# A change to a kernel

A Trainium2 kernel in raw Bass. Each change is traced through the code before it is run; then its result is given, and at the end why.

## The inputs

The reference program's inputs, by name, type and shape:

~~~text
L0_attn_a_x: float32 [8, 512, 256]
L0_attn_a_W_in: float32 [1024, 256]
L0_attn_a_conv_w: float32 [512, 4]
L0_attn_a_conv_b: float32 [512]
L0_attn_a_W_x: float32 [96, 512]
L0_attn_a_W_dt: float32 [512, 64]
L0_attn_a_b_dt: float32 [512]
L0_attn_a_A_log: float32 [512, 16]
L0_attn_a_Dp: float32 [512]
L0_attn_a_W_out: float32 [256, 512]
L0_attn_b_q_w: float32 [256, 256]
L0_attn_b_k_w: float32 [256, 256]
L0_attn_b_v_w: float32 [256, 256]
L0_attn_b_conv_q_w: float32 [256, 4]
L0_attn_b_conv_k_w: float32 [256, 4]
L0_attn_b_conv_v_w: float32 [256, 4]
L0_attn_b_b_w: float32 [256, 8]
L0_attn_b_mix_w: float32 [256, 8]
L0_attn_b_mix_b: float32 [8]
L0_attn_b_mix_bias: float32 [8]
L0_attn_b_o_norm_w: float32 [32]
L0_attn_b_o_w: float32 [256, 256]
L0_ffn_gate_w: float32 [32, 256]
L0_ffn_gate_b: float32 [32]
L0_ffn_w1: float32 [32, 257, 1024]
L0_ffn_w2: float32 [32, 1025, 256]
~~~

## The kernel

This version passes the check below. Parts that the changes do not touch are left out, as marked.

~~~python
from contextlib import ExitStack
import concourse.bass as bass
from concourse import mybir
ALU = mybir.AluOpType
ACT = mybir.ActivationFunctionType
F32 = mybir.dt.float32
AX_X = mybir.AxisListType.X
ds = bass.ds
P = 128
B, L, D = 8, 512, 256
ST = L // P
KD = D // P
BANK = 512
# ... lines 14 to 20 left out
E, HID, TOP = 32, 1024, 8
EG, EQ = 4, 32
NG = E // EG
GP = NG // 2
QB = 4
HALVES = B // QB
MH = HID // P
class Mem:
    def __init__(self, nc, ctx):
        self.nc, self.ctx, self.sems = nc, ctx, []
    def sb(self, name, *shape):
        return self.ctx.enter_context(self.nc.sbuf_tensor(name, list(shape), F32))
    def sem(self, name):
        self.sems.append(self.nc.alloc_semaphore(name))
        return self.sems[-1]
    def end_phase(self):
        self.nc.clear_and_free_semaphores(self.sems)
        self.nc.all_engine_barrier()
class Chain:
    def __init__(self, eng, sem, base):
        self.eng, self.sem, self.base, self.n = eng, sem, base, 0
    def step(self, ins):
        self.n += 1
        ins.then_inc(self.sem, 1)
    def wait(self, passed=None):
        self.eng.wait_ge(self.sem, self.base + self.n)
        if passed:
            self.eng.sem_inc(passed, 1)
def free_bcast(ap, axis, n):
    shape = list(ap.shape)
    shape.insert(axis, n)
    return ap.unsqueeze(axis).to_broadcast(shape)
class NormSems:
    def __init__(self, m, tag):
        self.stats, self.turn, self.mv, self.std, self.rstd, self.xln = (
            m.sem(f"{tag}_{s}") for s in ("ln_stats", "ln_turn", "ln_mean_var", "ln_std", "ln_rstd", "ln_done"))
class NormBufs:
    def __init__(self, m, tag):
        self.stats = m.sb(f"{tag}_bn_stats", P, ST, 6)
        self.mv = m.sb(f"{tag}_mean_var", P, ST, 2)
        self.std = m.sb(f"{tag}_std", P, ST)
        self.rstd = m.sb(f"{tag}_rstd", P, ST)
def norm_vector(nc, dve, b, x, out, nb, ns):
    for st in range(ST):
        nc.vector.bn_stats(nb.stats[:, st, :], x[:, st, :]).then_inc(ns.stats, 1)
    carried_wait(dve, ns.turn, (ns.stats, ST * (b + 1)))
    for st in range(ST):
        nc.vector.bn_aggr(nb.mv[:, st, :], nb.stats[:, st, :]).then_inc(ns.mv, 1)
    dve.wait_ge(ns.std, b + 1)
    nc.vector.reciprocal(nb.rstd[:, :], nb.std[:, :]).then_inc(ns.rstd, 1)
    dve.wait_ge(ns.rstd, b + 1)
    for st in range(ST):
        nc.vector.tensor_scalar(out[:, st, :], x[:, st, :], nb.mv[:, st, 0:1], nb.rstd[:, st:st + 1],
                                ALU.subtract, ALU.mult).then_inc(ns.xln, 1)
def norm_scalar(nc, act, b, nb, ns, eps):
    act.wait_ge(ns.mv, ST * (b + 1))
    nc.scalar.activation(nb.std[:, :], nb.mv[:, :, 1], ACT.Sqrt, bias=eps[:, :]).then_inc(ns.std, 1)
def transpose_tiles(nc, xln, ident, banks, done):
    for kt in range(KD):
        for st in range(ST):
            ins = nc.tensor.transpose(banks[kt][:, st * P:(st + 1) * P], xln[:, st, kt * P:(kt + 1) * P], ident[:, :])
        ins.then_inc(done, 1)
def carried_wait(eng, passed, *waits):
    for sem, value in waits:
        if not isinstance(value, int) or value > 0:
            eng.wait_ge(sem, value)
    eng.sem_inc(passed, 1)
def token_major(x_dram, b):
    if isinstance(b, int):
        return x_dram[b].rearrange("(s p) d -> p s d", p=P)
    return x_dram[ds(b, 1), :, :].rearrange("o (s p) d -> p (o s) d", p=P)
class Weights:
    def __init__(self, m, tag, w1, w2):
# ... lines 94 to 104 stand in the diff
    NJ = P // 32
    NG4 = NS // NJ
    CB = P // 32
    RING = 5
    CHUNKS = 3
    QPB = DT * NG4
    NQ = B * QPB
    NK = 2 * NQ
    def by_pool(k):
        return k % 2 == 1 and (k // 2) % 4 != 3
    pool_upto, n_pool = [], 0
    for k in range(NK):
        n_pool += by_pool(k)
        pool_upto.append(n_pool)
    vector_upto = [k + 1 - pool_upto[k] for k in range(NK)]
    ZBANK = (0, 1, 1, 0)
    DBANK = (1, 0, 1, 0)
    with ExitStack() as ctx:
        m = Mem(nc, ctx)
        w_in = m.sb("w_in", P, KD, 2 * DI)
        w_x = m.sb("w_x", P, DT, RK + 2 * NS)
        w_dt = m.sb("w_dt", RK, DI)
        w_out = m.sb("w_out", P, DT, D)
        conv_w = m.sb("conv_w", P, DT, KC)
        conv_b = m.sb("conv_b", P, DT)
        b_dt = m.sb("b_dt", P, DT)
        dp = m.sb("dp", P, DT)
        a_log = m.sb("a_log", P, DT * CB, NS)
        a_neg = m.sb("a_neg", P, DT * CB, NG4)
        dp_diag = m.sb("dp_diag", P, DT, P)
        sel = m.sb("sel", P, 32)
        zeros = m.sb("zeros", P, 2)
        x = m.sb("x_mamba", P, ST, D)
        x_res = m.sb("x_res", P, ST, D)
        bn = m.sb("bn_stats", P, ST, 6)
        mv = m.sb("mean_var", P, ST, 2)
        lnv = m.sb("ln_var", P, ST)
        rstd = m.sb("rstd", P, ST)
        nmr = m.sb("neg_mean_rstd", P, ST)
        xt = m.sb("xt", P, KD, L)
        xpad = [m.sb(f"xpad{i}", P, KC - 1 + L) for i in range(2)]
        zs = [m.sb(f"z_silu{i}", P, DT, L) for i in range(2)]
        xc = [m.sb(f"x_conv{i}", P, DT, L) for i in range(2)]
        dbc = m.sb("dbc", RK + 2 * NS, L)
        delta = m.sb("delta", P, DT, L)
        dx = m.sb("delta_x", P, DT, L)
        delta_rep = [m.sb(f"delta_rep{i}", P, CB, L) for i in range(CHUNKS)]
        dx_rep = [m.sb(f"dx_rep{i}", P, CB, L) for i in range(CHUNKS)]
        b_rep = [m.sb(f"b_rep{i}", P, NG4, L) for i in range(2)]
        c_rep = [m.sb(f"c_rep{i}", P, NG4, L) for i in range(2)]
        ring = [m.sb(f"state{i}", P, CB, L) for i in range(RING)]
        S = {k: m.sem("ma_" + k) for k in (
            "params_loaded", "w_in_loaded", "conv_loaded", "proj_loaded", "a_exp", "a_ready", "dp_diag", "sel_ready", "pads_zero", "x_loaded", "res_loaded",
            "ln_stats", "ln_mv", "ln_var", "ln_rstd", "ln_shift", "ln_done", "xt_psum", "xt_ready", "xp_psum", "xp_read",
            "conv_step", "conv_done", "xc_ready", "z_psum", "z_read", "dbc_psum", "dbc_ready", "bc_stored",
            "b_loaded0", "b_loaded1", "c_loaded0", "c_loaded1", "delta_psum", "soft_abs", "soft_exp", "soft_ln", "delta_ready", "dx_ready",
            "d_stored0", "d_stored1", "d_stored2", "d_stored3", "delta_loaded0", "delta_loaded1", "delta_loaded2",
            "dx_loaded0", "dx_loaded1", "dx_loaded2", "decay_ready", "bx_ready", "scan_done", "hc_vector", "hc_pool",
            "sum_done", "y_gated", "out_psum", "out_added", "x_stored")}
        N_PARAMS = 2 + NJ
        def xbank(b, t):
            return mbank[t % 2] if b else banks[4 + t]
        def dbank(b, t):
            return mbank[DBANK[t]] if b else banks[4 + t]
        def half(k):
            return k // 32, k // 8 % 4, k // 2 % 4, k % 2
        def decay_bank(k):
            return banks.whole[:, 4 + 2 * (k % 2):6 + 2 * (k % 2), :]
        with nc.Block() as block:
            @block.sync
            def _(sp):
                def load_x(b):
                    if b:
                        sp.wait_ge(S["xt_psum"], KD * b)
                    sp.dma_start(x[:, :, :], token_major(x_in, b)).then_inc(S["x_loaded"], 16)
# ... lines 180 to 182 left out
                def load_replicated(b, which):
                    rep, name = ((b_rep, "b"), (c_rep, "c"))[which]
                    for j in range(NJ):
                        rows = scratch[b, which * NS + j:(which + 1) * NS:NJ, :]
# ... lines 187 to 201 left out
                def load_chunk(b, t):
# ... lines 203 to 207 left out
                    for dst, src, sem in ((delta_rep, delta_dram, "delta_loaded"), (dx_rep, dx_dram, "dx_loaded")):
                        blocks = src[b, t * P:(t + 1) * P, :].rearrange("(c d) l -> d c l", d=32)
                        for j in range(NJ):
                            sp.dma_start(dst[u % CHUNKS][32 * j:32 * j + 32, :, :], blocks).then_inc(
                                S[f"{sem}{u % CHUNKS}"], 16)
                def load_residual(b):
                    if b:
                        sp.wait_ge(S["x_stored"], 16 * b)
                    sp.dma_start(x_res[:, :, :], token_major(x_in, b)).then_inc(S["res_loaded"], 16)
                def store_x(b):
                    sp.wait_ge(S["out_added"], 2 * b + 2)
                    sp.dma_start(token_major(x_out, b), x_res[:, :, :]).then_inc(S["x_stored"], 16)
# ... lines 220 to 265 left out
                sp.wait_ge(S["x_stored"], 16 * B)
# ... lines 267 to 311 left out
            def _(act):
                def norm_root(b):
# ... lines 314 to 316 left out
                    nc.scalar.activation(rstd[:, :], lnv[:, :], ACT.Exp, scale=-0.5).then_inc(S["ln_rstd"], 1)
                def norm_apply(b):
                    act.wait_ge(S["ln_shift"], b + 1)
                    for st in range(ST):
                        ins = nc.scalar.activation(x[:, st, :], x[:, st, :], ACT.Identity, bias=nmr[:, st:st + 1],
                                                   scale=rstd[:, st:st + 1])
                    ins.then_inc(S["ln_done"], 1)
                def xt_copies(b):
                    for kt in range(KD):
                        act.wait_ge(S["xt_psum"], KD * b + kt + 1)
                        nc.scalar.copy(xt[:, kt, :], mbank[kt][:, :]).then_inc(S["xt_ready"], 1)
                def last_tap(b, t):
# ... lines 329 to 332 left out
                    nc.scalar.copy(xpad[t % 2][:, KC - 1:], bank[:, :])
# ... lines 334 to 346 left out
                def copy_dbc(b):
# ... lines 348 to 350 left out
                    nc.scalar.copy(dbc[:, :], mbank[0][0:RK + 2 * NS, :]).then_inc(S["dbc_ready"], 1)
# ... lines 352 to 367 left out
                def half_decay(k):
# ... lines 369 to 379 left out
                    if k < 2 or not by_pool(k - 2):
                        nc.scalar.copy(dec[:, :, 0], zeros[:, :])
# ... lines 382 to 446 left out
            def _(dve):
# ... lines 448 to 454 left out
                def norm_shift(b):
                    dve.wait_ge(S["ln_rstd"], b + 1)
                    nc.vector.scalar_tensor_tensor(nmr[:, :], mv[:, :, 0], -1.0, rstd[:, :], ALU.mult,
# ... lines 458 to 505 left out
                nc.vector.tensor_reduce(sel[:, :], ident[:, :].rearrange("p (j d) -> p d j", d=32), AX_X,
                                        ALU.add).then_inc(S["sel_ready"], 1)
# ... lines 508 to 548 left out
            def _(pe):
# ... lines 550 to 639 left out
                pe.wait_ge(S["sel_ready"], 1)
# ... lines 641 to 646 left out
                        project_out(n - 2)
                    if n < B:
                        if i == 2:
                            project_x(n, 0)
                            project_x(n, 1)
                        if i == 4:
                            project_x(n, 2)
                            project_x(n, 3)
                        if i == 6:
                            project_z(n, 0)
                            project_z(n, 1)
                        if i == 7:
                            project_dbc(n)
                        if i == 8:
                            project_delta(n, 0)
                            project_delta(n, 1)
                        if i == 10:
                            project_delta(n, 2)
                            project_delta(n, 3)
                        if i == 12:
                            project_z(n, 2)
                            project_z(n, 3)
                project_out(B - 1)
        m.end_phase()
def moe_phase(nc, banks, consts, x_in, x_out, prm, tag):
    ident, eps = consts["ident"], consts["eps"]
    with ExitStack() as ctx:
        m = Mem(nc, ctx)
        weights = Weights(m, tag, prm["w1"], prm["w2"])
        gate = m.sb(f"{tag}_gate", P, KD, E)
        gate_b = m.sb(f"{tag}_gate_b", P, 1)
        b2 = m.sb(f"{tag}_b2", P, D)
        x = m.sb(f"{tag}_x", P, B, ST, D)
        xt = [m.sb(f"{tag}_xt{i}", P, KD, L) for i in range(2)]
        stats = m.sb(f"{tag}_bn_stats", P, B * ST, 6)
        mv = m.sb(f"{tag}_mean_var", P, B * ST, 2)
        lnv = m.sb(f"{tag}_ln_var", P, B * ST)
        rstd = m.sb(f"{tag}_rstd", P, B * ST)
        std = m.sb(f"{tag}_std", P, B * ST)
        probs = [m.sb(f"{tag}_probs{i}", P, L) for i in range(HALVES)]
        nmax = [m.sb(f"{tag}_nmax{i}", P, 1) for i in range(HALVES)]
        total = [m.sb(f"{tag}_total{i}", P, 1) for i in range(HALVES)]
        inv = [m.sb(f"{tag}_inv{i}", P, 1) for i in range(HALVES)]
        top = [m.sb(f"{tag}_top{i}", P, TOP) for i in range(HALVES)]
        rest = [m.sb(f"{tag}_rest{i}", P, L) for i in range(HALVES)]
        route = m.sb(f"{tag}_route", P, HALVES, L)
        route_t = m.sb(f"{tag}_route_t", P, ST, P)
        mrg = m.sb(f"{tag}_merged_e", P, D)
        merged = m.sb(f"{tag}_merged", P, KD, E, B)
        mg = [m.sb(f"{tag}_merged_g{s}", P, KD, EG, EQ) for s in range(2)]
        b1 = [m.sb(f"{tag}_b1_{s}", P, HID) for s in range(2)]
        hid = xt[0][:, :, :].rearrange("p k l -> p (k l)")
        hid_t = xt[1][:, :, :].rearrange("p k l -> p (k l)").rearrange("p (k c) -> p k c", c=P)
        o_sb = [mrg, m.sb(f"{tag}_o1", P, D)]
        sel = m.sb(f"{tag}_sel", P, NG, HALVES, P)
        o_all = rest[0][:, :].rearrange("p (h d) -> p h d", d=D)
        S = {k: m.sem(f"{tag}_{k}") for k in (
            "gate_loaded", "gate_b_loaded", "b2_loaded", "zeroed", "stats", "mv", "ln_var", "rstd", "std", "xln", "xt_psum",
# ... lines 705 to 711 stand in the diff
        with nc.Block() as block:
            @block.sync
            def _(sp):
                for b in range(B):
                    sp.dma_start(x[:, b, :, :], token_major(x_in, b)).then_inc(x_loaded[b], 16)
                for s in range(2):
# ... lines 718 to 749 stand in the diff
                    rows = slice(j * EQ, (j + 1) * EQ)
# ... lines 751 to 756 stand in the diff
            @block.scalar
            def _(act):
                act.dma_start(gate[:, :, :], prm["gate_wT"].rearrange("(k p) e -> p k e", p=P)).then_inc(S["gate_loaded"], 16)
                for q in range(QB):
                    act.dma_start(gate_b[q * E:(q + 1) * E, :], prm["gate_b"].unsqueeze(1)).then_inc(S["gate_b_loaded"], 16)
                nc.scalar.preload_act_table_set("natural_log_exp_and_others")
                def root(b):
                    cols = slice(b * ST, (b + 1) * ST)
                    act.wait_ge(S["mv"], ST * (b + 1))
                    nc.scalar.activation(lnv[:, cols], mv[:, cols, 1], ACT.Ln, bias=eps[:, :]).then_inc(S["ln_var"], 1)
                    act.wait_ge(S["ln_var"], b + 1)
                    nc.scalar.activation(rstd[:, cols], lnv[:, cols], ACT.Exp, scale=-0.5).then_inc(S["rstd"], 1)
                def transposed(b):
                    for kt in range(KD):
                        act.wait_ge(S["xt_psum"], b * KD + kt + 1)
                        if b >= 2:
                            act.wait_ge(S["logit_psum"], b - 1)
                        nc.scalar.copy(xt[b % 2][:, kt, :], banks[2 * (b % 2) + kt][:, :]).then_inc(S["xt_ready"], 1)
                def exponential(half):
                    act.wait_ge(S[f"soft{half}"], 2)
                    nc.scalar.activation(probs[half][:, :], probs[half][:, :], ACT.Exp, bias=nmax[half][:, :],
                                         accum_out=total[half][:, :]).then_inc(S["exp_done"], 1)
                def restore(tiles):
                    act.wait_ge(S["std"], 1)
                    for t in tiles:
                        act.wait_ge(S["mrg_psum"], t // (QB * ST) + 1)
                        tile = x[:, t // ST, t % ST, :]
                        nc.scalar.activation(tile, tile, ACT.Identity, bias=mv[:, t, 0:1], scale=std[:, t:t + 1]).then_inc(
                            S["x_again"], 1)
                for b in range(B):
                    root(b)
                    if b:
                        transposed(b - 1)
# ... lines 790 to 795 stand in the diff
                    act.wait_ge(S["pre_ready"], n + 1)
                    nc.scalar.activation(hid, hid, ACT.Gelu).then_inc(S["gelu_ready"], 1)
                    act.wait_ge(S["ht_psum"], 2 * n + 2)
                    nc.scalar.copy(hid_t[:, MH // 2:, :].rearrange("p k c -> p (k c)"), banks[5][:, :]).then_inc(
# ... lines 800 to 805 stand in the diff
                    dve.wait_ge(x_loaded[b], 16)
                    for t in range(b * ST, (b + 1) * ST):
                        nc.vector.bn_stats(stats[:, t, :], x[:, b, t % ST, :]).then_inc(S["stats"], 1)
                    dve.wait_ge(S["stats"], ST * (b + 1))
                    for t in range(b * ST, (b + 1) * ST):
                        nc.vector.bn_aggr(mv[:, t, :], stats[:, t, :]).then_inc(S["mv"], 1)
                def normalise(b):
                    dve.wait_ge(S["rstd"], b + 1)
                    for t in range(b * ST, (b + 1) * ST):
                        tile = x[:, b, t % ST, :]
                        nc.vector.tensor_scalar(tile, tile, mv[:, t, 0:1], rstd[:, t:t + 1], ALU.subtract,
                                                ALU.mult).then_inc(S["xln"], 1)
                def logits_and_maximum(half):
                    ch = Chain(dve, S[f"soft{half}"], 0)
                    dve.wait_ge(S["logit_psum"], QB * (half + 1))
                    ch.step(nc.vector.tensor_scalar(probs[half][:, :], logit_bank[half][:, :], gate_b[:, :], None, ALU.add))
                    ch.wait()
                    ch.step(nc.vector.tensor_reduce(nmax[half][:, :], probs[half][:, :], AX_X, ALU.max, negate=True))
                def choose(half):
                    ch = Chain(dve, S[f"soft{half}"], 2)
                    dve.wait_ge(S["exp_done"], half + 1)
                    ch.step(nc.vector.reciprocal(inv[half][:, :], total[half][:, :]))
                    ch.wait()
                    ch.step(nc.vector.tensor_scalar(probs[half][:, :], probs[half][:, :], inv[half][:, :], None, ALU.mult))
                    ch.wait()
                    ch.step(nc.vector.max(top[half][:, :], probs[half][:, :]))
                    ch.wait()
                    ch.step(nc.vector.match_replace(rest[half][:, :], top[half][:, :], probs[half][:, :], 0.0))
                    ch.wait()
# ... lines 835 to 840 stand in the diff
                    dve.wait_ge(S["mrg_psum"], half + 1)
                    nc.vector.tensor_copy(mrg[:, :], banks[6][:, 0:D]).then_inc(S["mrg_ready"], 1)
                    dve.wait_ge(S["merged_psum"], half + 1)
                    for t in range(KD):
                        nc.vector.tensor_copy(
                            merged[:, t, :, half * QB:(half + 1) * QB],
                            banks[7][:, t * P:(t + 1) * P].rearrange("p (q e) -> p e q", q=QB)).then_inc(S["merged_ready"], 1)
                statistics(0)
                for b in range(B):
                    if b + 1 < B:
                        statistics(b + 1)
                    if b == 1:
                        dve.wait_ge(S["gate_b_loaded"], 16 * QB)
                    normalise(b)
                    if b == B - 2:
# ... lines 856 to 865 stand in the diff
                    s = n % 2
                    if n >= 2:
                        dve.wait_ge(S["h_psum"], n - 1)
                    for t in range(KD):
                        ins = nc.vector.tensor_copy(mg[s][:, t, :, 0:B], merged[:, t, n * EG:(n + 1) * EG, :])
                    ins.then_inc(S["mg_ready"], 1)
                    dve.wait_ge(S["h_psum"], n + 1)
                    dve.wait_ge(S[f"b1_loaded{s}"], 16 * EG * (n // 2 + 1))
                    if n:
                        dve.wait_ge(S["gelu_ready"], n)
                        dve.wait_ge(S["ht_psum"], 2 * n)
                    for c in range(2):
                        ins = nc.vector.tensor_tensor(hid[:, c * BANK:(c + 1) * BANK], banks[2 * s + c][:, :],
                                                      b1[s][:, c * BANK:(c + 1) * BANK], ALU.add)
                    ins.then_inc(S["pre_ready"], 1)
                    dve.wait_ge(S["ht_psum"], 2 * n + 1)
                    nc.vector.tensor_copy(hid_t[:, 0:MH // 2, :].rearrange("p k c -> p (k c)"), banks[4][:, :]).then_inc(
                        S["ht_ready"], 1)
# ... lines 884 to 889 stand in the diff
                nc.vector.tensor_tensor(o_all[:, :, :], banks[7][:, :].rearrange("p (h d) -> p h d", d=D),
                                        free_bcast(b2[:, :], 1, HALVES), ALU.add).then_inc(S["o_all_ready"], 1)
                dve.wait_ge(S["x_again"], TILES)
                for half in range(HALVES):
                    for c in range(2):
                        dve.wait_ge(S["y_psum"], 2 * half + c + 1)
                        for q in range(QB):
                            pair = x[:, half * QB + q, 2 * c:2 * c + 2, :].rearrange("p s d -> p (s d)")
                            nc.vector.tensor_tensor(pair, pair, banks[2 * q + c][:, :], ALU.add).then_inc(S["y_added"], 1)
            @block.tensor
            def _(pe):
                def turn(b):
                    pe.wait_ge(S["xln"], ST * (b + 1))
                    if b >= 2:
                        pe.wait_ge(S["xt_ready"], KD * (b - 1))
                    transpose_tiles(nc, x[:, b, :, :], ident, banks[2 * (b % 2):2 * (b % 2) + 2], S["xt_psum"])
                def logits(b):
                    half, q = b // QB, b % QB
                    pe.wait_ge(S["xt_ready"], KD * (b + 1))
                    for k in range(KD):
                        ins = nc.tensor.matmul(logit_bank[half][q * E:(q + 1) * E, :], gate[:, k, :], xt[b % 2][:, k, :],
                                               start=(k == 0), stop=(k == KD - 1))
                    ins.then_inc(S["logit_psum"], 1)
                def place(n):
                    pe.wait_ge(S["o_ready"], n + 1)
                    for half in range(HALVES):
                        ins = nc.tensor.matmul(banks[7][:, half * D:(half + 1) * D], sel[:, n, half, :], o_sb[n % 2][:, :],
                                               start=(n == 0 and half == 0), stop=(n == NG - 1), skip_group_check=True)
                    ins.then_inc(S["o_placed"], 1)
                turn(0)
                pe.wait_ge(S["gate_loaded"], 16)
                for b in range(B):
                    if b + 1 < B:
                        turn(b + 1)
                    logits(b)
                for half in range(HALVES):
                    pe.wait_ge(S["route_ready"], half + 1)
                    for st in range(ST):
                        ins = nc.tensor.transpose(banks[5][:, st * P:(st + 1) * P], route[:, half, st * P:(st + 1) * P], ident[:, :])
                    ins.then_inc(S["route_t_psum"], 1)
                    pe.wait_ge(S["route_t_ready"], half + 1)
                    for st in range(ST):
                        for q in range(QB):
                            ins = nc.tensor.matmul(banks[6][q * E:(q + 1) * E, 0:D], route_t[:, st, q * E:(q + 1) * E],
                                                   x[:, half * QB + q, st, :], start=(st == 0), stop=(st == ST - 1))
# ... lines 935 to 940 stand in the diff
                pe.wait_ge(S["merged_ready"], KD * HALVES)
                pe.wait_ge(S["sel_ready"], 1 + EG)
                for n in range(NG):
                    s = n % 2
                    pe.wait_ge(S["mg_ready"], n + 1)
                    pe.wait_ge(weights.loaded[s][0], 16 * (n // 2) + 16)
                    if n >= 2:
                        pe.wait_ge(S["pre_ready"], n - 1)
                    for c in range(2):
                        for t in range(KD):
                            for j in range(EG):
                                ins = nc.tensor.matmul(banks[2 * s + c][j * EQ:(j + 1) * EQ, :], mg[s][:, t, j, :],
                                                       weights.w1[s][:, j, t, c * BANK:(c + 1) * BANK],
                                                       start=(t == 0), stop=(t == KD - 1))
                    ins.then_inc(S["h_psum"], 1)
                    if n:
                        place(n - 1)
                    pe.wait_ge(S["gelu_ready"], n + 1)
                    if n:
                        pe.wait_ge(S["ht_ready"], 2 * n)
                    for k in range(MH):
                        ins = nc.tensor.transpose(banks[4 + k // (MH // 2)][:, k % (MH // 2) * P:(k % (MH // 2) + 1) * P],
# ... lines 963 to 975 stand in the diff
                for half in range(HALVES):
                    for c in range(2):
                        if half:
                            pe.wait_ge(S["y_added"], QB * (c + 1))
                        for st in range(2 * c, 2 * c + 2):
                            for q in range(QB):
                                rows = slice(q * E, (q + 1) * E)
                                ins = nc.tensor.matmul(banks[2 * q + c][:, (st % 2) * D:(st % 2 + 1) * D],
                                                       route[rows, half, st * P:(st + 1) * P], o_all[rows, half, :],
                                                       start=True, stop=True)
                        ins.then_inc(S["y_psum"], 1)
        m.end_phase()
def delta_phase(nc, banks, consts, x_in, x_out, prm, n_scratch, t_scratch):
    ident, eps = consts["ident"], consts["eps"]
    NT = 3 * KD
    NP = 4
    TAU = ST
    GROUPS = B // NP
    NU = GROUPS * TAU
    SPG = TAU * CT
    NSTEP = GROUPS * SPG
    COPIES = 3
    SLOTS = 4 * CT
    ORDER = (2, 3, 0, 1, 4, 5)
    HC = C // 2
    QC = HC // 2
    u_bank, o_bank, fbank = banks[0], banks[1], banks[6:8]
    s_bank = lambda p: banks[2 + p]
    def with_state(k):
        return k + 1 - (k // SPG + 1)
    def leaving_state(k):
        return k + 1 - (k + 1) // SPG
    with ExitStack() as ctx:
        m_ = Mem(nc, ctx)
        w_qkv = m_.sb("w_qkv", P, KD, 3 * D)
        w_gates = m_.sb("w_gates", P, KD, C)
        w_o = m_.sb("w_o", P, KD, D)
        conv_w = m_.sb("conv_w_qkv", P, NT, KC)
        gate_bias = m_.sb("gate_bias", 64, 2)
        gate_bias_sum = m_.sb("gate_bias_sum", 64, 1)
        o_norm = m_.sb("o_norm", P, 1)
        eps_l2 = m_.sb("eps_l2", P, 1)
        neg_strict = m_.sb("neg_strict", P, C)
        upper = m_.sb("upper", P, C)
        neg_ident = m_.sb("neg_ident", P, P)
        head_sel = m_.sb("head_sel", P, 2 * KD, C)
        x = m_.sb("x_delta", P, CT, D)
        x_res = m_.sb("x_res_delta", P, CT, D)
        bn = m_.sb("bn_stats_delta", P, CT, 6)
        mv = m_.sb("mean_var_delta", P, CT, 2)
        lnv = m_.sb("ln_var_delta", P, CT)
        rstd = m_.sb("rstd_delta", P, CT)
        nmr = m_.sb("neg_mean_rstd_delta", P, CT)
        xt = m_.sb("xt_delta", P, KD, L)
        xpad = m_.sb("xpad_qkv", P, NT, NP, KC - 1 + P)
        raw = m_.sb("conv_qkv", P, NT, NP, P)
        feats = [m_.sb(f"feat{i}", P, 2 * KD, CT, P) for i in range(COPIES)]
        v_feat = m_.sb("v_feat", P, KD, CT, P)
# ... lines 1034 to 1066 left out
        S = {k: m_.sem("de_" + k) for k in (
            "qkv_loaded", "conv_loaded", "gates_loaded", "out_loaded", "zeroed", "neg_ident", "masks", "bias_ready", "w_o_ready", "lane_init", "x_loaded", "ln_stats", "ln_mv",
# ... lines 1069 to 1072 left out
            "t_loaded0", "t_loaded1", "t_scaled", "vn_psum", "x_chunk", "y_ready", "u_psum", "u_ready", "s_psum", "s_ready", "s_ready_act", "o_psum", "o_read",
            "o_added", "o_sq", "o_ms", "o_ln", "o_r", "o_scaled", "ot_psum", "ot_ready", "res_loaded", "out_psum",
            "out_added", "x_stored")}
# ... lines 1076 to 1112 left out
        def state_blocks(g):
            rows = slice(g * DK, (g + 1) * DK)
            return (banks.whole[rows, 2:2 + NP, 0:KD * DK].rearrange("r p (h e) -> r p h e", e=DK), state[rows, :, :, rows])
# ... lines 1116 to 1119 left out
        with nc.Block() as block:
            @block.sync
            def _(sp):
# ... lines 1123 to 1132 left out
                def iteration(conv, front, solve, chain, tail):
                    if tail is not None:
                        if tail:
                            sp.wait_ge(S["x_stored"], 64 * tail)
# ... lines 1137 to 1140 left out
                        for p in range(NP):
                            sp.dma_start(unit_rows(x_out, tail, p), x_res[32 * p:32 * p + 32, :, :]).then_inc(
                                S["x_stored"], 16)
# ... lines 1144 to 1170 left out
                sp.wait_ge(S["x_stored"], 64 * NU)
            @block.gpsimd
            def _(pool):
                nc.gpsimd.memset(w_gates[:, :, :], 0.0).then_inc(S["zeroed"], 1)
                nc.gpsimd.memset(gate_bias[:, :], 0.0).then_inc(S["zeroed"], 1)
                nc.gpsimd.memset(head_sel[:, :, :], 0.0).then_inc(S["zeroed"], 1)
# ... lines 1177 to 1183 left out
                pool.wait_ge(S["zeroed"], 3)
# ... lines 1185 to 1198 left out
                def solve_below(s, part):
                    ch = Chain(pool, S["solve_pool"], SOLVE_POOL * s + STEPS * part)
                    if s or part:
                        ch.wait()
                    if part == 0:
# ... lines 1204 to 1269 left out
            def _(act):
                def last_tap(w, j):
# ... lines 1272 to 1277 left out
                    nc.scalar.copy(xpad[:, t, :, KC - 1:], bank[:, :].rearrange("c (p l) -> c p l", p=NP))
# ... lines 1279 to 1285 left out
                def iteration(conv, front, solve, chain, tail):
                    a, f, c = conv, front, chain
                    for m in range(SLOTS):
                        n, phase = m // 4, m % 4
                        if chain is not None:
                            k = CT * c + n
                            if phase == 0 and k % SPG:
                                act.wait_ge(S["x_chunk"], with_state(k))
                                nc.scalar.copy(y[:, :], u_bank[:, 0:D]).then_inc(S["y_ready"], 1)
# ... lines 1295 to 1298 left out
                            if phase == 2 and k % SPG != SPG - 1:
                                act.wait_ge(S["s_psum"], leaving_state(k))
                                for g in (2, 3):
                                    blocks, place = state_blocks(g)
                                    ins = nc.scalar.copy(place, blocks)
# ... lines 1304 to 1317 left out
                        if conv is not None and m == 4:
# ... lines 1319 to 1321 left out
                            nc.scalar.activation(rstd[:, :], lnv[:, :], ACT.Exp, scale=-0.5).then_inc(S["ln_rstd"], 1)
                        if tail is not None and m == 5:
                            for kt in range(KD):
                                act.wait_ge(S["ot_psum"], KD * tail + kt + 1)
                                nc.scalar.copy(ot[:, kt, :], fbank[kt][:, :]).then_inc(S["ot_ready"], 1)
# ... lines 1327 to 1336 left out
                        if conv is not None and m == 7:
                            act.wait_ge(S["ln_shift"], a + 1)
                            for n_ in range(CT):
                                ins = nc.scalar.activation(x[:, n_, :], x[:, n_, :], ACT.Identity, bias=nmr[:, n_:n_ + 1],
                                                           scale=rstd[:, n_:n_ + 1])
# ... lines 1342 to 1367 left out
                        if conv is not None and m == 10:
                            if a:
                                act.wait_ge(S["stat_psum"], a)
                            for kt in range(KD):
                                act.wait_ge(S["xt_psum"], KD * a + kt + 1)
                                nc.scalar.copy(xt[:, kt, :].rearrange("c (p n i) -> c p n i", n=CT, p=NP),
                                               by_batch(fbank[kt])).then_inc(S["xt_ready"], 1)
                        if front is not None and m == 11:
                            for n_ in range(CT):
                                act.wait_ge(S["tok_psum"], CT * f + n_ + 1)
                                nc.scalar.copy(toks[f % COPIES][:, n_, :], fbank[n_ % 2][:, :]).then_inc(S["tok_ready"], 1)
# ... lines 1379 to 1386 left out
                act.wait_ge(S["zeroed"], 3)
# ... lines 1388 to 1399 left out
            def _(dve):
# ... lines 1401 to 1431 left out
                def solve_below(s, part):
                    ch = Chain(dve, S["solve"], SOLVE * s + 2 * (HC - 1) + 1 + 2 * part)
                    ch.wait()
                    if part == 0:
# ... lines 1436 to 1442 left out
                def mask_gram(f, g):
                    dve.wait_ge(S["gram_psum"], 2 * f + g // 2 + 1)
                    grams = fbank[g % 2][:, :].rearrange("a (hh n w i) -> a w hh n i", hh=KD, n=CT, w=2)
                    for which, (dst, mask, sem) in ((1, (n_tok, None, "n_read")), (0, (attn_ts[f % COPIES], upper, "attn_read"))):
# ... lines 1447 to 1449 left out
                        nc.vector.tensor_tensor(out, grams[:, which], factor, ALU.mult).then_inc(S[sem], 1)
                def read_o(k):
                    w, n = k // CT, k % CT
                    dve.wait_ge(S["o_psum"], k + 1)
# ... lines 1454 to 1457 left out
                def iteration(conv, front, solve, chain, tail):
                    a, f, c = conv, front, chain
                    for m in range(SLOTS):
# ... lines 1461 to 1494 left out
                        if conv is not None and m == 5:
                            dve.wait_ge(S["ln_rstd"], a + 1)
                            nc.vector.scalar_tensor_tensor(nmr[:, :], mv[:, :, 0], -1.0, rstd[:, :], ALU.mult,
# ... lines 1498 to 1516 left out
                        if front is not None and m == 10:
# ... lines 1518 to 1521 left out
                            nc.vector.reciprocal(gates[:, :, :], gates[:, :, :]).then_inc(S["gate_ready"], 1)
# ... lines 1523 to 1544 left out
            def _(pe):
# ... lines 1546 to 1603 left out
                def attn_times_u(k):
# ... lines 1605 to 1611 left out
                    ins.then_inc(S["o_psum"], 1)
# ... lines 1613 to 1764 left out
def build(nc, a, out):
    ctx = ExitStack()
    with ctx:
        m = Mem(nc, ctx)
        banks = Banks(ctx.enter_context(nc.psum_tensor("psum", [P, 8, BANK], F32)))
# ... lines 1770 to 1776 left out
        const_ready = m.sem("const_ready")
# ... lines 1778 to 1786 left out
        steps = [lambda i, o: mamba_phase(nc, banks, consts, i, o, a, bc_scratch, delta_dram, dx_dram),
                 lambda i, o: moe_phase(nc, banks, consts, i, o, a, "moe1"),
                 lambda i, o: delta_phase(nc, banks, consts, i, o, a, n_scratch, t_scratch),
                 lambda i, o: moe_phase(nc, banks, consts, i, o, a, "moe2")]
# ... lines 1791 to 1794 left out
_PLAIN = {_A + "x": "x", _A + "conv_w": "conv_w", _A + "A_log": "A_log",
          **{_B + n: n for n in ("q_w", "k_w", "v_w", "conv_q_w", "conv_k_w", "conv_v_w", "b_w", "mix_w", "mix_b",
                                 "mix_bias", "o_norm_w", "o_w")},
          _F + "gate_b": "gate_b", _F + "w1": "w1", _F + "w2": "w2"}
# ... lines 1799 to 1817 left out
~~~

## The check

Each version is built for the chip and then run in the instruction-level simulator with its race detector on. The run must end, and the outputs must be finite and agree with the reference within bounds. A version can fail by a data race, a semaphore race, a deadlock, NaN or inf, wrong values, a read of memory that it has not written, or a refusal by the build. The simulator fills memory that was never written with NaN and refuses most reads of bytes that still belong to an earlier tile.

## Change 1, to the kernel above

~~~diff
--- before.py
+++ after.py
@@ -94,11 +94,16 @@
         self.w1_dram, self.w2_dram = w1, w2
         self.w1 = [m.sb(f"{tag}_w1_set{s}", P, EG, KD, HID) for s in range(2)]
         self.w2 = [m.sb(f"{tag}_w2_set{s}", P, EG, MH, D) for s in range(2)]
+        self.last_half = m.sem(f"{tag}_w2_last_half_loaded")
         self.loaded = [[m.sem(f"{tag}_w{which}_set{s}_loaded") for which in (1, 2)] for s in range(2)]
     def load(self, nc, s, which, group):
         slots, dram, rows, per = ((self.w1, self.w1_dram, D, KD), (self.w2, self.w2_dram, HID, MH))[which - 1]
         nc.sync.dma_start(slots[s][:, :, :, :], dram[ds(group * EG, EG), 0:rows, :].rearrange(
             "e (p t) n -> p e t n", t=per)).then_inc(self.loaded[s][which - 1], 16)
+    def load_half(self, nc, s, half, group):
+        e0 = half * EG // 2
+        nc.sync.dma_start(self.w2[s][:, e0:e0 + EG // 2, :, :], self.w2_dram[ds(group * EG + e0, EG // 2), 0:HID, :].rearrange(
+            "e (p t) n -> p e t n", t=MH)).then_inc(self.last_half if half else self.loaded[s][1], 16)
 def mamba_phase(nc, banks, consts, x_in, x_out, prm, scratch, delta_dram, dx_dram):
     ident, eps = consts["ident"], consts["eps"]
     ybank, mbank = banks[0:2], banks[2:4]
@@ -705,7 +710,7 @@
             "xt_ready", "logit_psum", "soft0", "soft1", "exp_done", "route_ready", "route_t_psum", "route_t_ready",
             "mrg_psum", "mrg_ready", "merged_psum", "merged_ready", "mg_ready", "b1_loaded0", "b1_loaded1", "h_psum", "pre_ready",
             "gelu_ready", "ht_psum", "ht_ready", "o_psum", "o_ready", "sel_ready", "o_placed", "o_all_ready",
-            "x_again", "y_psum", "y_added", "x_stored")}
+            "x_again", "y_psum", "y_added", "x_stored", "x_stored_act")}
         x_loaded = [m.sem(f"{tag}_x_loaded{b}") for b in range(B)]
         logit_bank = (banks[4], banks[7])
         TILES = B * ST
@@ -718,32 +723,30 @@
                     for which in (1, 2):
                         weights.load(nc, s, which, s)
                 for n in range(2, NG):
-                    for which, used in ((1, "pre_ready"), (2, "o_psum")):
-                        sp.wait_ge(S[used], n - 1)
-                        weights.load(nc, n % 2, which, n)
+                    sp.wait_ge(S["pre_ready"], n - 1)
+                    weights.load(nc, n % 2, 1, n)
+                    sp.wait_ge(S["o_psum"], n - 1)
+                    if n < NG - 1:
+                        weights.load(nc, n % 2, 2, n)
+                    else:
+                        weights.load_half(nc, n % 2, 0, n)
+                        weights.load_half(nc, n % 2, 1, n)
                 for half in range(HALVES):
                     for c in range(2):
-                        for q in range(QB):
+                        for q in range(0, QB, 1 + half):
                             b = half * QB + q
                             sp.wait_ge(S["y_added"], (2 * half + c) * QB + q + 1)
                             sp.dma_start(token_major(x_out, b)[:, 2 * c:2 * c + 2, :], x[:, b, 2 * c:2 * c + 2, :]).then_inc(
                                 S["x_stored"], 16)
-                sp.wait_ge(S["x_stored"], 16 * 2 * B)
+                sp.wait_ge(S["x_stored"], 16 * 3 * QB)
+                sp.wait_ge(S["x_stored_act"], 16 * QB)
             @block.gpsimd
             def _(pool):
-                for s in range(2):
-                    nc.gpsimd.memset(mg[s][:, :, :, :], 0.0).then_inc(S["zeroed"], 1)
-                    nc.gpsimd.memset(b1[s][:, :], 0.0).then_inc(S["zeroed"], 1)
-                pool.wait_ge(S["zeroed"], 4)
                 def load_b1(n):
                     for j in range(EG):
                         row = weights.w1_dram[ds(n * EG + j, 1), D, :]
                         pool.dma_start(b1[n % 2][j * EQ:j * EQ + B, :], row.partition_broadcast(B)).then_inc(
                             S[f"b1_loaded{n % 2}"], 16)
-                for n in range(2):
-                    load_b1(n)
-                for q in range(QB):
-                    pool.dma_start(b2[q * E:(q + 1) * E, :], weights.w2_dram[:, HID, :]).then_inc(S["b2_loaded"], 16)
                 nc.gpsimd.memset(sel[:, :, :, :], 0.0).then_inc(S["sel_ready"], 1)
                 pool.wait_ge(S["sel_ready"], 1)
                 for j in range(EG):
@@ -751,6 +754,16 @@
                     nc.gpsimd.affine_select(out=sel[rows, :, :, :], in_=sel[rows, :, :, :], compare_op=ALU.not_equal, fill=1.0,
                                             base=-j, pattern=[[-EG, NG], [P, HALVES], [1, P]],
                                             channel_multiplier=-E).then_inc(S["sel_ready"], 1)
+                pool.wait_ge(S["sel_ready"], 1 + EG)
+                pool.wait_ge(S["xln"], B * ST)
+                for s in range(2):
+                    nc.gpsimd.memset(mg[s][:, :, :, :], 0.0).then_inc(S["zeroed"], 1)
+                    nc.gpsimd.memset(b1[s][:, :], 0.0).then_inc(S["zeroed"], 1)
+                pool.wait_ge(S["zeroed"], 4)
+                for n in range(2):
+                    load_b1(n)
+                for q in range(QB):
+                    pool.dma_start(b2[q * E:(q + 1) * E, :], weights.w2_dram[:, HID, :]).then_inc(S["b2_loaded"], 16)
                 for n in range(2, NG):
                     pool.wait_ge(S["pre_ready"], n - 1)
                     load_b1(n)
@@ -790,6 +803,15 @@
                 exponential(0)
                 transposed(B - 1)
                 exponential(1)
+                act.wait_ge(S["route_t_psum"], 1)
+                nc.scalar.copy(route_t[:, :, :].rearrange("p s c -> p (s c)"), banks[5][:, :]).then_inc(S["route_t_ready"], 1)
+                act.wait_ge(S["mrg_psum"], 1)
+                nc.scalar.copy(mrg[:, :], banks[6][:, 0:D]).then_inc(S["mrg_ready"], 1)
+                act.wait_ge(S["merged_psum"], 1)
+                for t in range(KD):
+                    nc.scalar.copy(merged[:, t, :, 0:QB],
+                                   banks[7][:, t * P:(t + 1) * P].rearrange("p (q e) -> p e q", q=QB)).then_inc(
+                        S["merged_ready"], 1)
                 nc.scalar.preload_act_table_set("gelu_and_others")
                 act.wait_ge(S["logit_psum"], B)
                 for n in range(NG):
@@ -800,6 +822,11 @@
                         S["ht_ready"], 1)
                     if 2 <= n < 6:
                         restore(range((n - 2) * 8, (n - 1) * 8))
+                for c in range(2):
+                    for q in range(1, QB, 2):
+                        act.wait_ge(S["y_added"], (2 + c) * QB + q + 1)
+                        act.dma_start(token_major(x_out, QB + q)[:, 2 * c:2 * c + 2, :],
+                                      x[:, QB + q, 2 * c:2 * c + 2, :]).then_inc(S["x_stored_act"], 16)
             @block.vector
             def _(dve):
                 def statistics(b):
@@ -835,6 +862,7 @@
                     nc.vector.tensor_tensor(route[:, half, :], probs[half][:, :], rest[half][:, :], ALU.subtract).then_inc(
                         S["route_ready"], 1)
                 def gathered(half):
+                    dve.wait_ge(S["route_t_ready"], half)
                     dve.wait_ge(S["route_t_psum"], half + 1)
                     nc.vector.tensor_copy(route_t[:, :, :].rearrange("p s c -> p (s c)"), banks[5][:, :]).then_inc(
                         S["route_t_ready"], 1)
@@ -856,10 +884,8 @@
                         logits_and_maximum(0)
                 choose(0)
                 logits_and_maximum(1)
-                gathered(0)
                 choose(1)
                 gathered(1)
-                nc.vector.reciprocal(std[:, :], rstd[:, :]).then_inc(S["std"], 1)
                 dve.wait_ge(S["merged_ready"], KD * HALVES)
                 dve.wait_ge(S["zeroed"], 4)
                 for n in range(NG):
@@ -884,6 +910,8 @@
                     dve.wait_ge(S["o_psum"], n + 1)
                     if n >= 2:
                         dve.wait_ge(S["o_placed"], n - 1)
+                    if n == 0:
+                        nc.vector.reciprocal(std[:, :], rstd[:, :]).then_inc(S["std"], 1)
                     nc.vector.tensor_copy(o_sb[s][:, :], banks[6][:, 0:D]).then_inc(S["o_ready"], 1)
                 dve.wait_ge(S["b2_loaded"], 16 * QB)
                 dve.wait_ge(S["o_placed"], NG)
@@ -935,6 +963,8 @@
                     ins.then_inc(S["mrg_psum"], 1)
                     pe.wait_ge(S["mrg_ready"], half + 1)
                     pe.wait_ge(S["soft1"], 1)
+                    if half:
+                        pe.wait_ge(S["merged_ready"], KD)
                     for t in range(KD):
                         ins = nc.tensor.transpose(banks[7][:, t * P:(t + 1) * P], mrg[:, t:D:KD], ident[:, :])
                     ins.then_inc(S["merged_psum"], 1)
@@ -963,13 +993,15 @@
                                                   hid[:, k:HID:MH], ident[:, :])
                         if k % (MH // 2) == MH // 2 - 1:
                             ins.then_inc(S["ht_psum"], 1)
-                    pe.wait_ge(weights.loaded[s][1], 16 * (n // 2) + 16)
                     pe.wait_ge(S["ht_ready"], 2 * n + 2)
-                    for k in range(MH):
-                        for j in range(EG):
-                            ins = nc.tensor.matmul(banks[6][j * EQ:(j + 1) * EQ, 0:D],
-                                                   hid_t[:, k, j * EQ:(j + 1) * EQ], weights.w2[s][:, j, k, :],
-                                                   start=(k == 0), stop=(k == MH - 1))
+                    for part in range(2 if n == NG - 1 else 1):
+                        pe.wait_ge(*((weights.loaded[s][1], 16 * (n // 2) + 16) if part == 0 else (weights.last_half, 16)))
+                        experts = range(EG) if n < NG - 1 else range(part * EG // 2, (part + 1) * EG // 2)
+                        for k in range(MH):
+                            for j in experts:
+                                ins = nc.tensor.matmul(banks[6][j * EQ:(j + 1) * EQ, 0:D],
+                                                       hid_t[:, k, j * EQ:(j + 1) * EQ], weights.w2[s][:, j, k, :],
+                                                       start=(k == 0), stop=(k == MH - 1))
                     ins.then_inc(S["o_psum"], 1)
                 place(NG - 1)
                 pe.wait_ge(S["o_all_ready"], 1)
~~~

### Trace

1. The hunks in order.
 - Weights: new semaphore `last_half`; `load_half` writes half the experts of `w2[s]`.
 - Semaphore list: adds `x_stored_act`.
 - Sync queue: the w2 load of group 7 is split; the second half stores only even q; final waits become 16*12 and 16*4.
 - Pool: the `sel` build moves first, then a wait on `xln`, then the memsets of `mg` and `b1`, then the loads of b1 and b2.
 - Scalar: copies of `route_t`, `mrg`, `merged` for half 0 (banks 5, 6, 7); four stores at the end.
 - Vector: `gathered(0)` is dropped; `gathered(1)` gains a `route_t_ready` wait; `std` moves to n == 0.
 - Tensor: a `merged_ready` wait before the half-1 transposes; the second matmul loop is split by experts for n = 7.

2. Split load. EG = 4, so `half * EG // 2` gives e0 = 0 or 2. Destination `w2[1][:, 0:2]` or `[:, 2:4]`, source rows 28..29 or 30..31. `loaded[1][1]` gets 16 from groups 1, 3, 5 and 7's first half; the reader at n = 7 waits 16*3+16 = 64. `last_half` gets 16, wait 16. Could increments from two loads mix? Group 7 is issued after `o_psum >= 6`, which follows group 5's w2 use, itself after its full count of 48. The buffer is free for the same reason. One new semaphore is in `m.sems`, so it is cleared with the rest.

3. Tensor loop at n = 7. Part 0: experts 0, 1; part 1: experts 2, 3. Outputs are `banks[6][j*32:(j+1)*32, 0:D]`, one quadrant per j. Does a start in part 1 clear part 0's sums? The Trainium skill's page PSUM gives the zero region as bank × written quadrants; each j has its own quadrant. `ins` ends as part 1's last matmul, and matmuls complete in order, so `o_psum` = 8 covers both. The removed `loaded` wait returns inside the loop after `ht_ready`; nothing between needs it. For n < 7 the order k, j is unchanged. Closed.

4. Stores. Half 0: c = 0, 1 and q = 0..3, 8 stores. Half 1: q = 0, 2 for each c, 4 stores: 12 = 3*QB. Scalar: q = 1, 3 for each c, 4 stores, thresholds (2+c)*4+q+1: 10, 12, 14, 16. Vector increments `y_added` in the order half, c, q, so item index (2*half+c)*4+q has value one greater. Match. The x slices and DRAM regions are disjoint. Sync waits 192 and 64, both full totals, before the block ends. All of Scalar's earlier instructions precede these stores in its queue; `restore` ends at n = 5, before `x_again` >= 32 is needed. No cycle.

5. Pool. `sel_ready`: 1 for the memset, then 4 affine selects; the total 5 is now also waited by Pool. Then `xln >= 32`, B*ST. Vector increments `xln` 4 per batch over 8 batches, with no wait on Pool work in `normalise`. So this is reached. Memsets of `mg` and `b1` count to 4, then DMAs write b1 rows; the wait orders memset before DMA. Vector waits `zeroed >= 4` before the n loop, and `b1_loaded` before reading b1. Pool then waits `pre_ready >= n-1` from n = 2: 1 at first, met by Vector's n = 0. PE waits `sel_ready` 5. `b2_loaded` is waited by Vector at the end. No cycle: Vector reaches `zeroed` after `normalise`, which Pool needs.

6. `mrg` is also `o_sb[0]`, and `hid`, `hid_t` lie on `xt`. Writers of `mrg`: Scalar (half 0), Vector (half 1), Vector again at n = 0, 2, 4 and 6. Half-1 write at Vector: waits `mrg_psum >= 2`. PE issues half 1's gather matmuls after the half-0 transposes that read `mrg`, and PE completes in order, so `mrg_psum` = 2 implies those reads are finished. The Scalar write is covered too: the half-0 transposes waited `mrg_ready` >= 1.

7. `route_t` and `route_t_ready`. Scalar makes it 1, Vector 2. PE waits 1 then 2. Could Vector's increment come first? `gathered(1)` waits `route_t_ready >= 1` and then `route_t_psum >= 2`. The write after PE's half-0 reads: PE's half-1 transposes into bank 5 wait `route_ready >= 2`; their `route_t_psum` = 2 completes after half-0 matmuls that read `route_t`, by PE order. Bank 5: do the half-1 transposes overwrite it while Scalar still reads half 0? PE waited `route_t_ready >= 1` before the half-0 matmuls, so the copy was done. Bank 6: half-1 matmuls follow `mrg_ready >= 1`, set by the Scalar copy.

8. `mrg_ready` and `merged_ready`. Vector's `mrg_ready` increment waits `mrg_psum >= 2`, after PE waited `mrg_ready >= 1`; ordered. `merged_ready`: Scalar adds 2, Vector adds 2 after `merged_psum >= 2`. PE now waits `merged_ready >= KD` = 2 before the half-1 transposes into bank 7, so Scalar's two reads of bank 7 have ended. All four increments reach 4, and only Scalar's can meet 2 first, since `merged_psum` = 2 follows that wait. Vector waits 4 before reading `merged`.

9. Bank 7 against `logit_bank[1]`. `logits_and_maximum(1)` reads bank 7 and its first step sets `soft1` to 1; PE waits `soft1 >= 1` before the half-0 transposes. Bank 4 is read for half 0 in `logits_and_maximum(0)`; bank 4 is next rewritten at n = 0, after the half-1 gather. Bank 5 is free of logits. Deadlock check: Scalar's half-0 copies follow `exponential(1)`, which waits `soft1 >= 2`, supplied by `logits_and_maximum(1)`, which precedes `choose(1)`. PE half 0 needs `route_ready` 1 from `choose(0)`, then Scalar; `choose(1)` needs `exp_done` 2, given before the copies. No loop.

10. `choose(1)` against half-0 consumers. It writes `probs[1]`, `rest[1]`, `route[:, 1]`; half-0 transposes read `route[:, 0]`. Disjoint. `o_all` lies on `rest[0]`, whose final use is in `choose(0)`. Does the removed `gathered(0)` carry a wait later Vector work needed? Vector formerly saw `mrg_psum` 1 and so on; it still sees the value 2 of each.

11. The half-0 copies as operands. Scalar `copy` with PSUM fp32 source, SBUF destination, is legal. The `merged` destination `[:, t, :, 0:QB]` has shape P, E, 4; the source rearranged is "p e q". The same views serve Vector's copy.

12. `std`. Read of `rstd` by Vector: written by Scalar, waited in `normalise` (`rstd >= 8`). Scalar waits `std >= 1` in `restore` at n = 2, after Vector's n = 0. At n = 0 Vector reaches the reciprocal after `o_psum >= 1`, which needs Scalar's n = 0 gelu and second copy only. No cycle. `restore` overwrites x tiles after `mrg_psum`, 1 or 2.

 Scalar also reads `mv` there, last written long before. Does `restore` see x fully read by PE? `mrg_psum` covers it. The `x_again` count stays 32.

13. `hid` on `xt[0]`: Vector's n = 0 write waits `h_psum >= 1`, later than all logits matmuls. `mg` at n = 0: Vector's copies land after the `zeroed` wait, now set later; PE reads the whole of `mg[s]` after `mg_ready`, itself after `zeroed` 4. The removed Pool position of the memsets leaves no earlier reader. Growth is one semaphore each, two per phase; the earlier passing code's total is not printed, so it cannot be counted against the limit; the mamba and moe phases clear theirs at the end, and the mamba list alone is longer than moe's.

14. Weighing. The riskiest access is PE's half-1 transposes into bank 7 while Scalar copies half 0 out; `pe.wait_ge(S["merged_ready"], KD)` closes it. Next is the pair of writers on `route_t_ready`, closed by `dve.wait_ge(S["route_t_ready"], half)` and by PE's chain. No fault is left standing, so the forecast is a pass, with some doubt over the semaphores shared by two engines.

Verdict before the run: it passes the check (chance of passing: 84 in 100).

### Result

The version passed the check. It also gave the right result on a Trainium2 chip.

## Why change 1 passed

A near version failed with a data race:

~~~text
PsumBankConflict: PSUM bank conflict (core 0): PE WRITE(psum) and the earlier Activation READ(psum) both use PSUM bank 7, partitions 0-31, and nothing orders them: the earlier instruction is Activation instruction #1026 and engine PE is only synchronized with Activation instructions through #1024.
Prior Instruction I-6135 : ACT TensorCopy out=[dt.float32@moe1_merged_set+256:[[512, 128], [8, 32], [1, 4]]] in=[dt.float32@psum_set+3712:[[4096, 128], [1, 32], [32, 4]]]  update:S[moe1_merged_ready]++1
[cut]
~~~

From that version to this one:

~~~diff
--- before.py
+++ after.py
@@ -95,4 +95,5 @@
         self.w1 = [m.sb(f"{tag}_w1_set{s}", P, EG, KD, HID) for s in range(2)]
         self.w2 = [m.sb(f"{tag}_w2_set{s}", P, EG, MH, D) for s in range(2)]
+        self.last_half = m.sem(f"{tag}_w2_last_half_loaded")
         self.loaded = [[m.sem(f"{tag}_w{which}_set{s}_loaded") for which in (1, 2)] for s in range(2)]
     def load(self, nc, s, which, group):
@@ -103,5 +104,5 @@
         e0 = half * EG // 2
         nc.sync.dma_start(self.w2[s][:, e0:e0 + EG // 2, :, :], self.w2_dram[ds(group * EG + e0, EG // 2), 0:HID, :].rearrange(
-            "e (p t) n -> p e t n", t=MH)).then_inc(self.loaded[s][1], 16)
+            "e (p t) n -> p e t n", t=MH)).then_inc(self.last_half if half else self.loaded[s][1], 16)
 def mamba_phase(nc, banks, consts, x_in, x_out, prm, scratch, delta_dram, dx_dram):
     ident, eps = consts["ident"], consts["eps"]
@@ -963,4 +964,6 @@
                     pe.wait_ge(S["mrg_ready"], half + 1)
                     pe.wait_ge(S["soft1"], 1)
+                    if half:
+                        pe.wait_ge(S["merged_ready"], KD)
                     for t in range(KD):
                         ins = nc.tensor.transpose(banks[7][:, t * P:(t + 1) * P], mrg[:, t:D:KD], ident[:, :])
@@ -993,5 +996,5 @@
                     pe.wait_ge(S["ht_ready"], 2 * n + 2)
                     for part in range(2 if n == NG - 1 else 1):
-                        pe.wait_ge(weights.loaded[s][1], 16 * (n // 2 + part) + 16)
+                        pe.wait_ge(*((weights.loaded[s][1], 16 * (n // 2) + 16) if part == 0 else (weights.last_half, 16)))
                         experts = range(EG) if n < NG - 1 else range(part * EG // 2, (part + 1) * EG // 2)
                         for k in range(MH):
~~~

Scalar and Tensor now share bank 7 across the two halves. Scalar copies half 0 out with `nc.scalar.copy(merged[:, t, :, 0:QB],`, and Tensor's half-1 transposes overwrite `banks[7][:, t * P:(t + 1) * P]`. Tensor's other half-1 waits do not cover those copies: `mrg_ready` comes from Vector's half-1 copy, and `soft1` was already met. The added `if half: pe.wait_ge(S["merged_ready"], KD)` does cover them. Only Scalar's two copies can raise the count to 2, because Vector's two increments follow `merged_psum` = 2, which follows this wait.

The near version lacks that wait. Its message names a PE write and an Activation read in bank 7. The printed read starts at psum+3712, which is 3584 + 128, and lands at merged+256: the t = 1 copy of half 0. PE was synchronized only through #1024 and the read is #1026. #1024 is likely the `mrg` copy, and the PE write likely the half-1 transposes. The message is cut, so the PE instruction is not printed.

The rule comes from the message: two engines in one PSUM bank and quadrant (here bank 7, partitions 0-31) need an order. The Trainium skill's PSUM page agrees that such overlap on one bank and quadrant is an error. In the kernel before the change Vector did both halves in order, and its half-1 `mrg` copy raised `mrg_ready` only after its half-0 `merged` copies.

The trace in hindsight. The forecast was right. Steps 8 and 14 decided it: step 8 closes bank 7 with "PE now waits `merged_ready >= KD` = 2 before the half-1 transposes", and step 14 names this as the riskiest access. The near version's message is that same pair of engines in that bank. The doubt over semaphores raised by two engines (`route_t_ready`, `mrg_ready`, `merged_ready`) is settled for the checker by the pass. The right result on the chip is a separate run. Step 13 left the semaphore total open because lines are left out; the build's acceptance settles it.

To carry over. When half of a PSUM evacuation moves from one engine to another, check that the next Tensor write to that bank waits on the new reader's own copies, since the old engine's program order no longer covers them.
